# Deeper software pipelining of the projection, residual and normalisation tail, with earlier staging, a later final denominator inversion and an earlier transposed-token copy

A Trainium2 kernel in raw Bass, reviewed for correctness before it was run.

## The reference

~~~python
import numpy as np
import jax
import jax.numpy as jnp
def _softmax(x, axis=-1):
    return jax.nn.softmax(x, axis=axis)
def _gelu(x):
    return jax.nn.gelu(x, approximate=True)
def _silu(x):
    return jax.nn.silu(x)
def _sigmoid(x):
    return jax.nn.sigmoid(x)
def _layernorm(x, axis=-1, eps=1e-05):
    m = jnp.mean(x, axis=axis, keepdims=True)
    v = jnp.var(x, axis=axis, keepdims=True)
    return (x - m) / jnp.sqrt(v + eps)
def _scatter_add(tgt, idx, src, axis=0):
    return tgt.at[idx].add(src)
def _segment_sum(src, seg, n):
    return jax.ops.segment_sum(src, seg, n)
kernel_name = 'mk_seq_preln_d1_jaxref_r8_4fbdae'
def setup_inputs(seed: int=0):
    np.random.seed(seed)
    _w = jnp.asarray
    def _L0_attn_setup():
        import jax, jax.numpy as jnp
        import numpy as np
        DIM = 128
        NHEAD = 16
        HEAD_DIM = DIM // NHEAD
        def _rotate_half(t):
            h = t.shape[-1] // 2
            return jnp.concatenate([-t[..., h:], t[..., :h]], axis=-1)
        key = jax.random.key(seed)
        ks = jax.random.split(key, 5)
        B, N = (4, 256)
        return {'x': jax.random.normal(ks[0], (B, N, DIM), dtype=jnp.float32), 'qkv_w': jax.random.normal(ks[1], (3 * DIM, DIM), dtype=jnp.float32) * 0.02, 'qkv_b': jax.random.normal(ks[2], (3 * DIM,), dtype=jnp.float32) * 0.02, 'proj_w': jax.random.normal(ks[3], (DIM, DIM), dtype=jnp.float32) * 0.02, 'proj_b': jax.random.normal(ks[4], (DIM,), dtype=jnp.float32) * 0.02}
    _L0_attn_in = _L0_attn_setup()
    def _L0_ffn_setup():
        import jax, jax.numpy as jnp
        import numpy as np
        B, S, H, E = (2, 1024, 128, 8)
        SCALE = 0.5
        key = jax.random.key(seed)
        k1, k2 = jax.random.split(key)
        x = jax.random.normal(k1, (B, S, H), dtype=jnp.float32)
        gate_w = jax.random.normal(k2, (E, H), dtype=jnp.float32) * 0.02
        coeff = SCALE * (1.0 + 0.05 * jnp.arange(E, dtype=jnp.float32))
        expert_w = coeff[:, None, None] * jnp.eye(H, dtype=jnp.float32)
        return {'x': x, 'gate_w': gate_w, 'expert_w': expert_w}
    _L0_ffn_in = _L0_ffn_setup()
    _d = {'L0_attn_x': _L0_attn_in['x'], 'L0_attn_qkv_w': _L0_attn_in['qkv_w'], 'L0_attn_qkv_b': _L0_attn_in['qkv_b'], 'L0_attn_proj_w': _L0_attn_in['proj_w'], 'L0_attn_proj_b': _L0_attn_in['proj_b'], 'L0_ffn_gate_w': _L0_ffn_in['gate_w'], 'L0_ffn_expert_w': _L0_ffn_in['expert_w']}
    _x0 = _d['L0_attn_x']
    _d['L0_attn_x'] = jax.random.normal(jax.random.fold_in(jax.random.key(seed), 1), (4, 1024, 128), dtype=_x0.dtype)
    del _x0
    return _d
def reference(L0_attn_x, L0_attn_qkv_w, L0_attn_qkv_b, L0_attn_proj_w, L0_attn_proj_b, L0_ffn_gate_w, L0_ffn_expert_w):
    def _L0_attn_ref(x, qkv_w, qkv_b, proj_w, proj_b):
        import jax, jax.numpy as jnp
        import numpy as np
        DIM = 128
        NHEAD = 16
        HEAD_DIM = DIM // NHEAD
        def _rotate_half(t):
            h = t.shape[-1] // 2
            return jnp.concatenate([-t[..., h:], t[..., :h]], axis=-1)
        B, N, D = x.shape
        H, hd = (NHEAD, HEAD_DIM)
        qkv = x @ qkv_w.T + qkv_b
        qkv = jnp.transpose(qkv.reshape(B, N, 3, H, hd), (2, 0, 3, 1, 4))
        q, k, v = (qkv[0], qkv[1], qkv[2])
        inv_freq = 1.0 / 10000.0 ** (jnp.arange(0, hd, 2, dtype=x.dtype) / hd)
        pos = jnp.arange(N, dtype=x.dtype)
        freqs = pos[:, None] * inv_freq[None, :]
        emb = jnp.concatenate([freqs, freqs], axis=-1)
        cos = jnp.cos(emb)[None, None, None]
        sin = jnp.sin(emb)[None, None, None]
        q = q * cos + _rotate_half(q) * sin
        k = k * cos + _rotate_half(k) * sin
        scale = hd ** (-0.5)
        attn = jnp.einsum('abhqd,abhkd->abhqk', q, k) * scale
        attn = jax.nn.softmax(attn, axis=-1)
        out = jnp.einsum('abhqk,bhkd->abhqd', attn, v)
        out = jnp.swapaxes(out, 1, 2).reshape(B, N, D)
        out = out @ proj_w.T + proj_b
        return out
    def _L0_ffn_ref(x, gate_w, expert_w):
        import jax, jax.numpy as jnp
        import numpy as np
        B, S, H, E = (2, 1024, 128, 8)
        SCALE = 0.5
        scores = jnp.einsum('bsh,eh->bse', x, gate_w)
        chosen = jnp.argmax(scores, axis=-1)
        onehot = jax.nn.one_hot(chosen, gate_w.shape[0], dtype=x.dtype)
        expert_out = jnp.einsum('bsh,efh->bsef', x, expert_w)
        return x + jnp.einsum('bsef,bse->bsf', expert_out, onehot)
    x = L0_attn_x
    x = x + _L0_attn_ref(_layernorm(x, axis=-1), L0_attn_qkv_w, L0_attn_qkv_b, L0_attn_proj_w, L0_attn_proj_b)
    x = x + _L0_ffn_ref(_layernorm(x, axis=-1), L0_ffn_gate_w, L0_ffn_expert_w)
    return x
_drawn_inputs = setup_inputs
def setup_inputs(seed=0):
    import zlib
    import numpy as np
    out = dict(_drawn_inputs(seed))
    spreads = {}
    factors = {'L0_attn_qkv_w': 8.0, 'L0_attn_qkv_b': 8.0, 'L0_attn_proj_w': 8.0, 'L0_attn_proj_b': 2.721}
    for name, (base, spread) in spreads.items():
        noise = np.random.default_rng([zlib.crc32(name.encode()), seed]).standard_normal(out[name].shape)
        drawn = base * np.exp(spread * noise) if base else spread * noise
        out[name] = jnp.asarray(drawn.astype(out[name].dtype))
    for name, factor in factors.items():
        out[name] = (out[name] * factor).astype(out[name].dtype)
    return out
~~~

## The kernel before

This version passed the check below.

Parts that the change does not touch are left out, as marked.

~~~python
import concourse.bass as bass
from concourse import mybir
from contextlib import ExitStack
P = 128
B, N, D = 4, 1024, 128
H, HD = 16, 8
E = 8
TILES = B * N // P
TPB = N // P
HALF = 512
UT = HALF // P
HEADS = B * H
SCALE = float(HD) ** -0.5
EPS = 1e-5
OR = HD + 1
CG = 32
Q_PARTS = [0, 1, 2, 0, 1, 0]
K_PARTS = [0, 0, 0, 1, 1, 2]
SPLITS = 3
PAIR = 2
SROWS = len(Q_PARTS) * PAIR * HD
BLOCK_AT = [K_PARTS.index(s) * PAIR * HD for s in range(SPLITS)]
GROUPS_C = P // HD
HALF_R = HALF // GROUPS_C
BLOCK = N // GROUPS_C
QH = 4
QUADS = HEADS // QH
STEPS = 32
LAG_S = 12
LUMP = 2
S_OFF = STEPS + LAG_S
V_OFF = S_OFF + LUMP + 1
T_DEN = V_OFF + STEPS + 8
T_PROJ, T_ROOT, T_GATES = 12, 15, 20
T_MAX = STEPS + 3
SLOTS = 8
EV = E // 2
def layer_kernel(nc, x, qkv_w, qkv_b, proj_w, proj_b, gate_w, expert_w, ident_rot_c, cos_c, sin_c, rank_c, mine_c, out, parts, max_rows, heads_t, rden_t):
    f32, bf16 = mybir.dt.float32, mybir.dt.bfloat16
    ALU, ACT, AX = mybir.AluOpType, mybir.ActivationFunctionType, mybir.AxisListType
    ctx = ExitStack()
    with ctx:
        def sb(name, shape, dt=f32):
            return ctx.enter_context(nc.sbuf_tensor(name, shape, dt))
        def pb(name, shape, dt=f32):
            return ctx.enter_context(nc.psum_tensor(name, shape, dt))
        def sem(name):
            return ctx.enter_context(nc.semaphore(name))
# ... lines 49 to 136 left out
        s_sc, s_exp, s_pv, s_vr, s_o = sem("scores_in_psum"), sem("exp_done"), sem("lump_done"), sem("v_ring_filled"), sem("half_in_sbuf")
        s_den, s_rd, s_rdst = sem("den_loaded"), sem("den_inverted"), sem("rden_stored")
        s_xb = sem("x_biased")
        t_at = [sem("attn_staged_even"), sem("attn_staged_odd")]
        t_an, t_y_ps = sem("attn_normalised"), sem("proj_in_psum")
        t_x1, t_bn, t_mv, t_std, t_rstd, t_z = sem("x1_made"), sem("t_bn_stats"), sem("t_mean_var"), sem("t_std"), sem("t_rstd"), sem("z_made")
        t_zt_ps, t_zt_sb, t_g_ps = sem("z_t_in_psum"), sem("z_t_in_sbuf"), sem("gate_in_psum")
        t_hit, t_best, t_rnk, t_brnk, t_oh = sem("best_hit"), sem("best_score"), sem("ranked"), sem("best_rank"), sem("onehot_made")
# ... lines 145 to 150 left out
        def at(t, off, base, it):
            q, u = divmod(t - off, STEPS)
            if isinstance(base, int) and not 0 <= base + q < QUADS:
                return None, 0, 0, 0
            return base + q, q % 2, it + q // 2, u
        def turns(eng, turn, peel=1, between=()):
            turn(0, 0, 0, 2 * peel * STEPS)
            with eng.Fori(peel, QUADS // 2) as it:
                turn(it * 2, it, 0, 2 * STEPS)
            start = 0
            for step, work in between:
                turn(QUADS, QUADS // 2, start, step)
                work()
                start = step
            turn(QUADS, QUADS // 2, start, T_DEN + 1)
        def sums_at(rows, g):
            return rows.rearrange("c (j n) -> c j n", j=H)[:, bass.ds((g % (H // QH)) * QH, QH), bass.ds((g // (H // QH)) * BLOCK, BLOCK)]
        def need(eng, semaphore, count):
            if not isinstance(count, int) or count > 0:
                eng.wait_ge(semaphore, count)
        UNITS = TILES // UT
        LOADS = SPLITS * 2
        STATS = [(0, TPB), (TPB, TILES)]
        def units(eng, unit, peel=0):
            for n in range(2 * peel):
                unit(n, n % 2, 2)
# ... lines 177 to 182 left out
        def _(sp):
# ... lines 184 to 224 left out
            def load_sums(g, par, k):
                sums = sums_at(heads_t[:, HD, :], g)
                sp.wait_ge(s_ost[par], 16 * QH * (k + 1))
                sp.dma_start(den[:, par, :], sums).then_inc(s_den, 16)
            def store_inverted(g, par):
                sp.dma_start(sums_at(rden_t, g), rden[:, par, :]).then_inc(s_rdst, 16)
            def feed(g, par, k, last=False):
                later = not isinstance(g, int) or g > 1
                if not last:
                    if isinstance(g, int) and g == 0:
                        sp.wait_ge(s_qpad, 1)
                        load_stack(0, g + 1, q_in, s_qin)
                        load_stack(1, g + 1, k_mx[:, 1 - par, :, :], s_kmx[1 - par])
                    else:
# ... lines 239 to 242 left out
                        load_stack(1, g + 1, k_mx[:, 1 - par, :, :], s_kmx[1 - par])
                need(sp, s_sc, (g - 1) * STEPS)
                load_stack(0, g, q_sc[:, par, :, :], s_qsc[par])
                if later:
                    store_quad(g - 2, par)
                    load_sums(g - 2, par, k - 1)
                    sp.wait_ge(s_rd, g - 1)
                sp.wait_ge(s_mt_sb, g + 1)
                sp.dma_start(max_rows[par], ms_t[:, par, :]).then_inc(s_mdram, 16)
                sp.wait_ge(s_mdram, 16 * (g + 1))
                sp.dma_start(q_sc[SROWS:SROWS + PAIR * SPLITS, par, :, :].rearrange("r a n -> r (a n)"), max_rows[par].rearrange("(r c) q -> r (c q)", r=PAIR * SPLITS)).then_inc(s_mrow, 16)
                if later:
                    store_inverted(g - 2, par)
            for f in range(2):
                park(f)
            parked(2)
            sp.wait_ge(s_zeros, 1)
            load_stack(0, 0, q_in, s_qin)
            load_stack(1, 0, k_mx[:, 0, :, :], s_kmx[0])
            with sp.Fori(2, UNITS) as f:
                park(f)
            parked(UNITS)
            for g in range(2):
                feed(g, g, 0)
            with sp.Fori(1, QUADS // 2 - 1) as it:
                for g in range(2):
                    feed(it * 2 + g, g, it)
            for g in range(QUADS - 2, QUADS):
                feed(g, g % 2, QUADS // 2 - 1, g == QUADS - 1)
            def stage(n, g):
                tok = bass.ds(n * HALF, HALF)
                sp.dma_start(a_raw[:, g, :], heads_t[:, 0:HD, tok]).then_inc(t_at[g], 16)
                sp.dma_start(a_rden[:, g, :], rden_t[:, tok].rearrange("c (a n) -> c a n", a=1).broadcast_to((GROUPS_C, HD, HALF))).then_inc(t_at[g], 16)
            sp.wait_ge(s_rdst, 16 * (QUADS - 2))
            for n in range(2):
                stage(n, n)
            store_quad(QUADS - 2, 0)
            load_sums(QUADS - 2, 0, QUADS // 2 - 1)
            sp.wait_ge(s_rd, QUADS - 1)
            store_inverted(QUADS - 2, 0)
            store_quad(QUADS - 1, 1)
            load_sums(QUADS - 1, 1, QUADS // 2 - 1)
            sp.wait_ge(s_rd, QUADS)
            store_inverted(QUADS - 1, 1)
            sp.wait_ge(s_rdst, 16 * QUADS)
            def store(n, g, ahead):
                if ahead == 2:
                    sp.wait_ge(t_an, n + 1)
                    stage(n + 2, g)
                sp.wait_ge(t_out, n + 1)
                sp.dma_start(out_t[:, bass.ds(n * UT, UT), :], y_all[:, bass.ds(n * UT, UT), :]).then_inc(s_out, 16)
            units(sp, store)
            sp.wait_ge(s_out, 16 * UNITS)
        @block.gpsimd
        def _(pool):
            nc.gpsimd.memset(eps_c[:, :], EPS).then_inc(s_eps, 1)
            for qk in range(2):
                nc.gpsimd.memset(credit[:, qk:qk + 1], 0.0).then_inc(s_parts[qk], 16 * SPLITS)
            nc.gpsimd.memset(credit[:, 4:5], 0.0).then_inc(s_res, 2)
            nc.gpsimd.memset(zeros[:, :, :, :], 0.0)
            nc.gpsimd.memset(v_ring[:, :, :, :, :], 1.0)
            pool.wait_ge(s_wqkv, 48)
            nc.gpsimd.tensor_copy(ident_bf[:, :], ident).then_inc(s_idbf, 1)
            def residues(f, g, ahead):
                for qk in range(2):
                    pool.wait_ge(s_hi, f * 2 + qk + 1)
                    nc.gpsimd.tensor_tensor(res1[:, qk, :], rope[:, qk, :], split_sb[:, qk, 0, :], ALU.subtract).then_inc(s_res, 1)
                for qk in range(2):
                    pool.wait_ge(s_mid, f * 2 + qk + 1)
                    nc.gpsimd.tensor_tensor(split_sb[:, qk, 2, :], res1[:, qk, :], split_sb[:, qk, 1, :], ALU.subtract).then_inc(s_lo, 1)
            units(pool, residues)
            pool.wait_ge(s_v_sb, UNITS + 1)
            pool.wait_ge(s_rows, 48)
            pool.wait_ge(s_xn, UNITS)
            def values(g, p):
                need(pool, s_pv, (g - 1) * (STEPS // LUMP))
                nc.gpsimd.tensor_copy(v_ring[:, p, :, :, 0:HD], v_all[:, bass.ds((g // (H // QH)) * TPB, TPB), bass.ds((g % (H // QH)) * QH * HD, QH * HD)]
                                      .rearrange("p t (j d) -> p t j d", d=HD)).then_inc(s_vr, 1)
            def split_max(g, p):
                pool.wait_ge(s_neg, g + 1)
                need(pool, s_mt_ps, g - 1)
                high, middle, low = [msp[:, p, :, s, :, :] for s in range(SPLITS)]
                nc.gpsimd.tensor_tensor(high, mneg[:, p, :, :, :], zeros[:, :, :, :], ALU.subtract).then_inc(s_mh, 1)
                pool.wait_ge(s_mh, g + 1)
                nc.gpsimd.tensor_tensor(mres[:, p, :, :, :], mneg[:, p, :, :, :], high, ALU.subtract).then_inc(s_mr, 1)
# ... lines 328 to 332 left out
                for j in range(PAIR):
                    ins = nc.gpsimd.tensor_tensor(to[:, :, j, :], stack, mine[:, j:j + 1].rearrange("p (a b) -> p a b", a=1).broadcast_to((P, 2, N)), ALU.mult)
                return ins
            def quad(g, p, k, last=False):
                pool.wait_ge(s_kmx[p], 16 * LOADS * (k + 1))
                need(pool, s_sc, (g - 1) * STEPS)
                only_mine(k_sc[:, p, :, :, :], k_mx[:, p, :, :]).then_inc(s_kpad, 1)
                if not last:
                    pool.wait_ge(s_qin, 16 * LOADS * (g + 2))
                    need(pool, s_nat, g * STEPS * 2)
                    only_mine(q_mx[:, 1 - p, :, :, :], q_in[:, :, :]).then_inc(s_qpad, 1)
                values(g, p)
                split_max(g, p)
            nc.gpsimd.tensor_tensor(x_sb[:, :, :], x_sb[:, :, :], pb_row[:, :].rearrange("p (a d) -> p a d", a=1).broadcast_to((P, TILES, D)), ALU.add).then_inc(s_xb, 1)
            for p in range(2):
                quad(p, p, 0)
            with pool.Fori(1, QUADS // 2 - 1) as it:
                for p in range(2):
                    quad(it * 2 + p, p, it)
            for p in range(2):
                quad(QUADS - 2 + p, p, QUADS // 2 - 1, p == 1)
            def normalise(n, g):
                pool.wait_ge(t_at[g], 32 * ((n - g) // 2 + 1))
                nc.gpsimd.tensor_tensor(a_t[:, g, :], a_raw[:, g, :], a_rden[:, g, :], ALU.mult).then_inc(t_an, 1)
            def combine(n, g, ahead):
                need(pool, t_out, n - 1)
                for t in range(UT):
                    c = n * UT + t + 1
                    pool.wait_ge(t_selV, c)
                    pool.wait_ge(t_selA, c)
                    nc.gpsimd.tensor_tensor(sel[:, t % 2, 0:4, :], sel[:, t % 2, 0:4, :], sel[:, t % 2, 4:8, :], ALU.add).then_inc(t_s4, 1)
                    pool.wait_ge(t_s4, c)
                    nc.gpsimd.tensor_tensor(sel2[:, g, t, :, :], sel[:, t % 2, 0:2, :], sel[:, t % 2, 2:4, :], ALU.add).then_inc(t_s2, 1)
                    if t == 0 and ahead == 2:
                        normalise(n + 2, g)
            normalise(0, 0)
            normalise(1, 1)
            units(pool, combine, 1)
        @block.scalar
        def _(act):
            act.wait_ge(s_eps, 1)
            def roots(c):
                first, end = STATS[c]
                act.wait_ge(s_mv, end)
                nc.scalar.activation(std[:, first:end], mv[:, first:end, 1], ACT.Sqrt, bias=eps_c[:, :]).then_inc(s_std, 1)
            def xt_copy(f, g):
                act.wait_ge(s_xt_ps, f + 1)
                nc.scalar.activation(xn_t[:, g, :], ps_m[:, :], ACT.Copy).then_inc(s_xt_sb, 1)
            def high_middle(f, g, ahead):
                for qk in range(2):
                    act.wait_ge(s_rope, f * 2 + qk + 1)
                    act.wait_ge(s_parts[qk], 16 * SPLITS * (f + 1))
                    nc.scalar.activation(split_sb[:, qk, 0, :], rope[:, qk, :], ACT.Copy).then_inc(s_hi, 1)
                if ahead:
                    xt_copy(f + 1, 1 - g)
                for qk in range(2):
                    act.wait_ge(s_res, f * 2 + qk + 1 + 2)
                    nc.scalar.activation(split_sb[:, qk, 1, :], res1[:, qk, :], ACT.Copy).then_inc(s_mid, 1)
            roots(0)
            xt_copy(0, 0)
            roots(1)
            units(act, high_middle)
            act.wait_ge(s_tw_ps, 1)
            nc.scalar.activation(ew_t[:, :, :].rearrange("p e d -> p (e d)"), ps_s[0][:, :], ACT.Copy)
            nc.scalar.activation(pw_t[:, :], ps_s[1][:, 0:P], ACT.Copy)
            nc.scalar.activation(gw_t[:, :], ps_s[1][:, P:P + E], ACT.Copy).then_inc(s_tw_sb, 1)
            def turn(base, it, start, end):
                for t in range(start, end):
                    g, par, k, u = at(t, S_OFF, base, it)
                    if g is not None:
                        if u % LUMP == 0:
                            need(act, s_pv, g * (STEPS // LUMP) + u // LUMP - SLOTS // LUMP + 1)
                        act.wait_ge(s_sc, g * STEPS + u + 1)
                        nc.scalar.activation(prob[:, u % SLOTS, :, :].rearrange("p a q -> p (a q)"), ps_s[u % 2][:, :], ACT.Exp, scale=SCALE).then_inc(s_exp, 1)
                    g, par, k, u = at(t, T_MAX, base, it)
                    if g is not None and u == 0:
                        act.wait_ge(s_mt_ps, g + 1)
                        need(act, s_mdram, 16 * (g - 1))
                        nc.scalar.activation(ms_t[:, par, :], ps_mt, ACT.Copy).then_inc(s_mt_sb, 1)
                    g, par, k, u = at(t, V_OFF + 1, base, it)
                    if g is not None and u % (STEPS // 2) == STEPS // 2 - LUMP:
                        half = u // (STEPS // 2)
                        act.wait_ge(s_pv, (g * 2 + half + 1) * (STEPS // 2 // LUMP))
                        need(act, s_ost[par], 16 * QH * k)
                        nc.scalar.activation(o_sb[:, par, half, :], ps_o[:, :], ACT.Copy).then_inc(s_o, 1)
            def root(n, g):
                act.wait_ge(t_mv, n * UT + UT)
                nc.scalar.activation(stdt[:, g, :], mvt[:, g, :, 1], ACT.Sqrt, bias=eps_c[:, :]).then_inc(t_std, 1)
            def z_copy(n, g):
                act.wait_ge(t_zt_ps, n + 1)
                nc.scalar.activation(z_t[:, g, :], ps_m[:, :], ACT.Copy).then_inc(t_zt_sb, 1)
            def select(n, g, t):
                act.wait_ge(t_e_ps, n * UT + t + 1)
                act.wait_ge(t_oh, n + 1)
                need(act, t_s2, n * UT + t - 1)
                for e in range(EV, E):
                    ins = nc.scalar.activation(sel[:, t % 2, e, :], ps_s[t % 2][:, e * D:(e + 1) * D], ACT.Copy, scale=onehot[:, g, t, e:e + 1])
                ins.then_inc(t_selA, 1)
            def tail_unit(n, g, ahead):
                select(n, g, 0)
                select(n, g, 1)
                if ahead:
                    root(n + 1, 1 - g)
                select(n, g, 2)
                if ahead:
                    z_copy(n + 1, 1 - g)
                select(n, g, 3)
            turns(act, turn, 1, [(T_ROOT, lambda: root(0, 0)), (T_GATES, lambda: z_copy(0, 0))])
            units(act, tail_unit, 1)
        @block.vector
        def _(dve):
            nc.vector.memset(credit[:, 2:3], 0.0).then_inc(s_rc, 2)
            nc.vector.memset(credit[:, 3:4], 0.0).then_inc(s_v_sb, 1)
            nc.vector.memset(q_in[SROWS:P, :, :], 0.0)
            nc.vector.memset(q_sc[SROWS:P, :, :, :], 0.0)
            nc.vector.memset(k_mx[SROWS:P, :, :, :], 1.0).then_inc(s_zeros, 1)
            def statistics(c):
                first, end = STATS[c]
                dve.wait_ge((s_x0, s_x)[c], 16)
                with dve.Fori(first // UT, end // UT) as it:
                    for t in range(UT):
                        nc.vector.bn_stats(bn6[:, bass.ds(it * UT + t, 1), :].rearrange("p a s -> p (a s)"), x_sb[:, bass.ds(it * UT + t, 1), :].rearrange("p a d -> p (a d)")).then_inc(s_bn, 1)
                dve.wait_ge(s_bn, end)
                for t in range(first, end):
                    nc.vector.bn_aggr(mv[:, t, :], bn6[:, t, :]).then_inc(s_mv, 1)
                dve.wait_ge(s_std, c + 1)
                nc.vector.reciprocal(rstd[:, first:end], std[:, first:end]).then_inc(s_rstd, 1)
                dve.wait_ge(s_rstd, c + 1)
            def normalise(f, g):
                for t in range(UT):
                    c = f * UT + t
                    ins = nc.vector.tensor_scalar(xn[:, g, t, :], x_sb[:, bass.ds(c, 1), :].rearrange("p a d -> p (a d)"),
                                                  mv[:, bass.ds(c, 1), 0:1].rearrange("p a s -> p (a s)"), rstd[:, bass.ds(c, 1)], ALU.subtract, ALU.mult)
                ins.then_inc(s_xn, 1)
            def rotate(f, g, ahead):
                if ahead:
                    normalise(f + 1, 1 - g)
                for qk in range(2):
                    n = f * 2 + qk
                    dve.wait_ge(s_qk_ps, n + 1)
                    for a, table in ((0, cos_t), (1, sin_t)):
                        to = rc[:, qk, a, :] if qk else rc[:, qk, a, :].rearrange("p (c r) -> p r c", r=HALF_R)
                        src, tab = ps_s[qk][:, a * HALF:(a + 1) * HALF], table[:, g * HALF:(g + 1) * HALF]
                        if not qk:
                            src, tab = src.rearrange("p (r c) -> p r c", r=HALF_R), tab.rearrange("p (r c) -> p r c", r=HALF_R)
                        ins = nc.vector.scalar_tensor_tensor(to, src, b_qk[:, a, qk:qk + 1], tab, ALU.add, ALU.mult)
# ... lines 479 to 492 left out
            dve.wait_ge(s_const, 48)
            units(dve, rotate)
            dve.wait_ge(s_rows, 48)
            dve.wait_ge(s_qin, 16 * LOADS)
            for j in range(PAIR):
                ins = nc.vector.tensor_scalar(q_mx[:, 0, :, j, :], q_in[:, :, :], mine[:, j:j + 1], None, ALU.mult)
            ins.then_inc(s_qpad, 1)
            def invert(g, par):
                dve.wait_ge(s_den, 16 * (g + 1))
                need(dve, s_rdst, 16 * (g - 1))
                nc.vector.reciprocal(rden[:, par, :], den[:, par, :]).then_inc(s_rd, 1)
            def turn(base, it, start, end):
                for t in range(start, end):
                    g, par, k, u = at(t, 0, base, it)
                    if g is not None:
                        if u == 0:
                            need(dve, s_neg, g - 1)
                        pair, half, tile = u % 2, u // 2 % 2, u // 4
                        for j in range(2):
# ... lines 512 to 514 left out
                        if u == STEPS - 1:
                            dve.wait_ge(s_mx, (g + 1) * STEPS * 2)
                            need(dve, s_msp, g - 1)
                            nc.vector.tensor_reduce(mneg[:, par, :, :, :], mx[:, par, :, :, :, :], AX.X, ALU.max, negate=True).then_inc(s_neg, 1)
                    g, par, k, u = at(t, T_DEN, base, it)
                    if g is not None and u == 0 and not (isinstance(g, int) and g == QUADS - 1):
                        invert(g, par)
            def residual(n, g):
                dve.wait_ge(t_y_ps, n + 1)
                nc.vector.tensor_tensor(x1[:, g, :, :], ps_nat[0][:, :].rearrange("p (t d) -> p t d", t=UT), x_sb[:, bass.ds(n * UT, UT), :], ALU.add).then_inc(t_x1, 1)
                dve.wait_ge(t_x1, n + 1)
                for t in range(UT):
                    nc.vector.bn_stats(bn6t[:, g, t, :], x1[:, g, t, :]).then_inc(t_bn, 1)
# ... lines 528 to 533 left out
                nc.vector.reciprocal(rstdt[:, g, :], stdt[:, g, :]).then_inc(t_rstd, 1)
                dve.wait_ge(t_rstd, n + 1)
                for t in range(UT):
                    ins = nc.vector.tensor_scalar(z[:, g, t, :], x1[:, g, t, :], mvt[:, g, t, 0:1], rstdt[:, g, t:t + 1], ALU.subtract, ALU.mult)
                ins.then_inc(t_z, 1)
                dve.wait_ge(t_z, n + 1)
                nc.vector.tensor_tensor(x1z[:, g, :, :], x1[:, g, :, :], z[:, g, :, :], ALU.add).then_inc(t_x1z, 1)
            def choose(n, g):
                gate = ps_m[:, 0:UT * E].rearrange("p (t e) -> p t e", e=E)
                over = (P, UT, E)
                dve.wait_ge(t_g_ps, n + 1)
                nc.vector.tensor_reduce(best[:, g, :], gate, AX.X, ALU.max).then_inc(t_best, 1)
                dve.wait_ge(t_best, n + 1)
                nc.vector.tensor_tensor(hit[:, g, :, :], gate, best[:, g, :].rearrange("p (t a) -> p t a", a=1).broadcast_to(over), ALU.is_equal).then_inc(t_hit, 1)
                dve.wait_ge(t_hit, n + 1)
                nc.vector.tensor_tensor(rnk[:, g, :, :], hit[:, g, :, :], rank[:, :, :], ALU.mult).then_inc(t_rnk, 1)
                dve.wait_ge(t_rnk, n + 1)
                nc.vector.tensor_reduce(brnk[:, g, :], rnk[:, g, :, :], AX.X, ALU.max).then_inc(t_brnk, 1)
                dve.wait_ge(t_brnk, n + 1)
                nc.vector.tensor_tensor(onehot[:, g, :, :], rnk[:, g, :, :], brnk[:, g, :].rearrange("p (t a) -> p t a", a=1).broadcast_to(over), ALU.is_equal).then_inc(t_oh, 1)
            def select(n, g, t):
                dve.wait_ge(t_e_ps, n * UT + t + 1)
                dve.wait_ge(t_oh, n + 1)
                need(dve, t_s2, n * UT + t - 1)
                nc.vector.tensor_tensor(sel[:, t % 2, 0:EV, :], ps_s[t % 2][:, 0:EV * D].rearrange("p (e d) -> p e d", d=D),
                                        onehot[:, g, t, 0:EV].rearrange("p (e a) -> p e a", a=1).broadcast_to((P, EV, D)), ALU.mult).then_inc(t_selV, 1)
            def finish(n, g):
                dve.wait_ge(t_s2, n * UT + UT)
                nc.vector.tensor_tensor(sel2[:, g, :, 0, :], sel2[:, g, :, 0, :], sel2[:, g, :, 1, :], ALU.add).then_inc(t_s1, 1)
                dve.wait_ge(t_s1, n + 1)
                dve.wait_ge(t_x1z, n + 1)
                nc.vector.tensor_tensor(y_all[:, bass.ds(n * UT, UT), :], sel2[:, g, :, 0, :], x1z[:, g, :, :], ALU.add).then_inc(t_out, 1)
            def tail_unit(n, g, ahead):
                select(n, g, 0)
                if not isinstance(n, int) or n > 0:
                    finish(n - 1, 1 - g)
                if ahead:
                    residual(n + 1, 1 - g)
                select(n, g, 1)
                if ahead:
                    second_norm(n + 1, 1 - g)
                select(n, g, 2)
                select(n, g, 3)
                if ahead:
                    choose(n + 1, 1 - g)
            def first_unit():
                dve.wait_ge(s_xb, 1)
                residual(0, 0)
                second_norm(0, 0)
                choose(0, 0)
            turns(dve, turn, 2, [(T_PROJ, first_unit)])
            invert(QUADS - 1, 1)
            units(dve, tail_unit, 1)
            finish(UNITS - 1, 1)
        @block.tensor
        def _(pe):
            mm = nc.tensor.matmul
            pe.wait_ge(s_wqkv, 48)
            id_rot = ident_rot[:, :, :].rearrange("p a f -> p (a f)")
            for qk in range(2):
                mm(ps_nat[0][:, qk * 2 * P:(qk + 1) * 2 * P], w_nat[:, qk, :], id_rot, start=True, stop=True)
            mm(ps_nat[1][:, 0:P], w_nat[:, 2, :], ident, start=True, stop=True)
            for a in range(2):
                ins = mm(ps_nat[1][:, P + 2 * a:P + 2 * a + 2], ident_rot[:, a, :], b_cols[:, :], start=True, stop=True)
            ins.then_inc(s_wt_ps, 1)
            def tokens_t(f, g):
                pe.wait_ge(s_xn, f + 1)
                for t in range(UT):
                    ins = nc.tensor.transpose(ps_m[:, t * P:(t + 1) * P], xn[:, g, t, :], ident)
                ins.then_inc(s_xt_ps, 1)
            def project(f, g, ahead):
                pe.wait_ge(s_xt_sb, f + 1)
                for qk in range(2):
                    pe.wait_ge(s_rc, f * 2 + qk + 1)
                    for a in range(2):
                        ins = mm(ps_s[qk][:, a * HALF:(a + 1) * HALF], w_t[:, 2 * qk + a, :], xn_t[:, g, :], start=True, stop=True)
                    ins.then_inc(s_qk_ps, 1)
                    if ahead and qk == 0:
                        tokens_t(f + 1, 1 - g)
                pe.wait_ge(s_v_sb, f + 1)
                for t in range(UT):
                    ins = mm(ps_o[:, t * P:(t + 1) * P], xn_t[:, g, t * P:(t + 1) * P], w_t[:, 4, :], start=True, stop=True)
                ins.then_inc(s_v_ps, 1)
            tokens_t(0, 0)
            pe.wait_ge(s_wt_sb, 1)
            units(pe, project)
            pe.wait_ge(s_rc, 2 * UNITS + 2)
            pe.wait_ge(s_v_sb, UNITS + 1)
# ... lines 622 to 627 left out
            MAX_ROWS_AFTER = (T_MAX - STEPS) * 2 - 1
            q_by_c = q_sc[:, :, :, :].rearrange("p g a (u c r) -> p g a c u r", u=2, r=HALF_R)
            def turn(base, it, start, end):
                for t in range(start, end):
                    g, par, k, u = at(t, 0, base, it)
                    if g is not None:
                        pair, half, tile = u % 2, u // 2 % 2, u // 4
                        if u == 0:
                            pe.wait_ge(s_kmx[par], 16 * LOADS * (k + 1))
                            pe.wait_ge(s_qpad, g + 1)
                        for j in range(2):
                            n = u * 2 + j
                            before = n - 3 if n >= 3 else (-1, -3, -2)[n]
                            need(pe, s_mx, g * STEPS * 2 + before + 1)
                            if n == MAX_ROWS_AFTER + 3:
                                need(pe, s_mt_sb, g)
                            mm(banks_mx[n % 3][:, :], q_mx[:, par, pair, j, tile * P:(tile + 1) * P], k_mx[:, par, pair, half * HALF:(half + 1) * HALF],
                               start=True, stop=True).then_inc(s_nat, 1)
                    g, par, k, u = at(t, S_OFF, base, it)
                    if g is not None:
                        pair, tile, half = u % 2, u // 2 % TPB, u // (2 * TPB)
                        if u == 0:
                            pe.wait_ge(s_qsc[par], 16 * LOADS * (k + 1))
                            pe.wait_ge(s_kpad, g + 1)
                            pe.wait_ge(s_mrow, 16 * (g + 1))
                            if isinstance(g, int) and g == 0:
                                pe.wait_ge(s_tw_sb, 1)
                        need(pe, s_exp, g * STEPS + u - 1)
                        for j in range(2):
                            ins = mm(ps_s[u % 2][:, j * HALF:(j + 1) * HALF], k_sc[:, par, pair, j, tile * P:(tile + 1) * P],
                                     q_by_c[:, par, pair, half * 8:(half + 1) * 8, :, :], start=True, stop=True)
                        ins.then_inc(s_sc, 1)
                    g, par, k, u = at(t, V_OFF, base, it)
                    if g is not None and u % LUMP == 0:
                        half = u // (STEPS // 2)
                        if u == 0:
                            pe.wait_ge(s_vr, g + 1)
                        if u % (STEPS // 2) == 0:
                            need(pe, s_o, g * 2 + half)
                        pe.wait_ge(s_exp, g * STEPS + u + LUMP)
                        for n in range(0, LUMP, 2):
                            tile, slot = (u + n) // 2 % TPB, (u + n) % SLOTS
                            for j in range(QH):
                                ins = mm(ps_o[j * CG:(j + 1) * CG, :], v_ring[:, par, tile, j, :], prob[:, slot + j // 2, j % 2, :],
                                         start=tile == 0, stop=tile == TPB - 1)
                        ins.then_inc(s_pv, 1)
                    g, par, k, u = at(t, T_MAX, base, it)
                    if g is not None and u == 0:
                        pe.wait_ge(s_msp, g + 1)
                        if not (isinstance(g, int) and g == QUADS - 1):
                            pe.wait_ge(s_mx, (g + 1) * STEPS * 2 + MAX_ROWS_AFTER + 1)
                        nc.tensor.transpose(ps_mt, msp[:, par, :, :, :, :].rearrange("p j s a t -> p (j s a t)"), ident_bf[:, :]).then_inc(s_mt_ps, 1)
            def attn_proj(n, g):
                pe.wait_ge(t_an, n + 1)
                for t in range(UT):
                    ins = mm(ps_nat[0][:, t * P:(t + 1) * P], a_t[:, g, t * P:(t + 1) * P], pw_t[:, :], start=True, stop=True)
                ins.then_inc(t_y_ps, 1)
            def z_transpose(n, g):
                pe.wait_ge(t_z, n + 1)
                need(pe, t_oh, n)
                for t in range(UT):
                    ins = nc.tensor.transpose(ps_m[:, t * P:(t + 1) * P], z[:, g, t, :], ident)
                ins.then_inc(t_zt_ps, 1)
            def gates(n, g):
                pe.wait_ge(t_zt_sb, n + 1)
                for t in range(UT):
                    ins = mm(ps_m[:, t * E:(t + 1) * E], z_t[:, g, t * P:(t + 1) * P], gw_t[:, :], start=True, stop=True)
                ins.then_inc(t_g_ps, 1)
            def experts(n, g, t):
                need(pe, t_selV, n * UT + t - 1)
                need(pe, t_selA, n * UT + t - 1)
                for half in range(2):
                    ins = mm(ps_s[t % 2][:, half * HALF:(half + 1) * HALF], z_t[:, g, t * P:(t + 1) * P],
                             ew_t[:, half * 4:(half + 1) * 4, :].rearrange("p e d -> p (e d)"), start=True, stop=True)
                ins.then_inc(t_e_ps, 1)
            def tail_unit(n, g, ahead):
                if ahead:
                    attn_proj(n + 1, 1 - g)
                for t in range(UT - 1):
                    experts(n, g, t)
                if ahead:
                    z_transpose(n + 1, 1 - g)
                experts(n, g, UT - 1)
                if ahead:
                    gates(n + 1, 1 - g)
            def first_gates():
                z_transpose(0, 0)
                gates(0, 0)
            turns(pe, turn, 1, [(T_PROJ, lambda: attn_proj(0, 0)), (T_GATES, first_gates)])
            units(pe, tail_unit, 1)
_INS = ["L0_attn_x", "L0_attn_qkv_w", "L0_attn_qkv_b", "L0_attn_proj_w", "L0_attn_proj_b", "L0_ffn_gate_w", "L0_ffn_expert_w"]
def _constants():
    import numpy as np
    f = np.arange(P)
    id_rot = np.zeros((P, 2, P), np.float32)
    id_rot[f, 0, f] = 1.0
    low = f % HD < HD // 2
    id_rot[np.where(low, f + HD // 2, f - HD // 2), 1, f] = np.where(low, -1.0, 1.0)
    inv_freq = (np.float32(1.0) / np.float32(10000.0) ** (np.arange(0, HD, 2, dtype=np.float32) / np.float32(HD))).astype(np.float32)
    angle = np.arange(N, dtype=np.float32)[None, :] * inv_freq[f % (HD // 2)][:, None]
    rank = np.tile(np.arange(E, 0, -1, dtype=np.float32), (P, UT, 1))
    r = np.arange(SROWS + PAIR * SPLITS)
    whose = np.where(r < SROWS, r // HD % PAIR, (r - SROWS) // SPLITS)
    mine = np.zeros((P, PAIR), np.float32)
    mine[r, whose] = 1.0
    return {"ident_rot": id_rot, "cos": np.cos(angle, dtype=np.float32), "sin": np.sin(angle, dtype=np.float32), "rank": rank, "mine": mine}
def kernel(**inputs):
    import numpy as _np
    import concourse.bacc as _bacc
    from concourse import mybir as _mybir
    from concourse.bass_utils import run_bass_kernel_spmd as _run
    nc = _bacc.Bacc("TRN2", target_bir_lowering=False, num_devices=1)
    arrays, args = {}, []
    for name in _INS:
        arrays[f"in_{name}"] = _np.ascontiguousarray(inputs[name])
    for name, a in _constants().items():
        arrays[f"const_{name}"] = _np.ascontiguousarray(a)
    for name, a in arrays.items():
        args.append(nc.dram_tensor(name, a.shape, _mybir.dt.float32, kind="ExternalInput").ap())
    out = nc.dram_tensor("out_0", (B, N, D), _mybir.dt.float32, kind="ExternalOutput").ap()
    parts = nc.dram_tensor("parts", (2, SPLITS, D, B * N), _mybir.dt.bfloat16).ap()
    max_rows = nc.dram_tensor("max_rows", (2, QH * SPLITS * TPB, P), _mybir.dt.bfloat16).ap()
    heads_t = nc.dram_tensor("heads_t", (GROUPS_C, OR, B * N), _mybir.dt.float32).ap()
    rden_t = nc.dram_tensor("rden_t", (GROUPS_C, B * N), _mybir.dt.float32).ap()
# ... lines 752 to 755 left out
~~~

## The change

The tail now runs the attention projection, the residual with its statistics and the square root two units ahead, not one, so the vector, scalar and tensor engines find their inputs ready. Units 2 and 3 are staged from DRAM before the last quad is stored, and the inversion and store of the last quad's denominators move into unit 1, because only units 6 and 7 need them. In the first phase the scalar engine copies the next unit's transposed tokens before it makes the high parts. A wait on `t_x1` guards the projection's PSUM bank, which is now refilled earlier.

~~~diff
--- before.py
+++ after.py
@@ -279,20 +279,24 @@
             store_quad(QUADS - 2, 0)
             load_sums(QUADS - 2, 0, QUADS // 2 - 1)
             sp.wait_ge(s_rd, QUADS - 1)
             store_inverted(QUADS - 2, 0)
+            for n in range(2, 4):
+                sp.wait_ge(t_an, n - 1)
+                stage(n, n % 2)
             store_quad(QUADS - 1, 1)
             load_sums(QUADS - 1, 1, QUADS // 2 - 1)
-            sp.wait_ge(s_rd, QUADS)
-            store_inverted(QUADS - 1, 1)
-            sp.wait_ge(s_rdst, 16 * QUADS)
             def store(n, g, ahead):
-                if ahead == 2:
+                if isinstance(n, int) and n == 1:
+                    sp.wait_ge(s_rd, QUADS)
+                    store_inverted(QUADS - 1, 1)
+                    sp.wait_ge(s_rdst, 16 * QUADS)
+                if ahead == 2 and not (isinstance(n, int) and n < 2):
                     sp.wait_ge(t_an, n + 1)
                     stage(n + 2, g)
                 sp.wait_ge(t_out, n + 1)
                 sp.dma_start(out_t[:, bass.ds(n * UT, UT), :], y_all[:, bass.ds(n * UT, UT), :]).then_inc(s_out, 16)
-            units(sp, store)
+            units(sp, store, 1)
             sp.wait_ge(s_out, 16 * UNITS)
         @block.gpsimd
         def _(pool):
             nc.gpsimd.memset(eps_c[:, :], EPS).then_inc(s_eps, 1)
@@ -362,9 +366,9 @@
                     pool.wait_ge(t_selA, c)
                     nc.gpsimd.tensor_tensor(sel[:, t % 2, 0:4, :], sel[:, t % 2, 0:4, :], sel[:, t % 2, 4:8, :], ALU.add).then_inc(t_s4, 1)
                     pool.wait_ge(t_s4, c)
                     nc.gpsimd.tensor_tensor(sel2[:, g, t, :, :], sel[:, t % 2, 0:2, :], sel[:, t % 2, 2:4, :], ALU.add).then_inc(t_s2, 1)
-                    if t == 0 and ahead == 2:
+                    if t == 1 and ahead == 2:
                         normalise(n + 2, g)
             normalise(0, 0)
             normalise(1, 1)
             units(pool, combine, 1)
@@ -378,14 +382,14 @@
             def xt_copy(f, g):
                 act.wait_ge(s_xt_ps, f + 1)
                 nc.scalar.activation(xn_t[:, g, :], ps_m[:, :], ACT.Copy).then_inc(s_xt_sb, 1)
             def high_middle(f, g, ahead):
+                if ahead:
+                    xt_copy(f + 1, 1 - g)
                 for qk in range(2):
                     act.wait_ge(s_rope, f * 2 + qk + 1)
                     act.wait_ge(s_parts[qk], 16 * SPLITS * (f + 1))
                     nc.scalar.activation(split_sb[:, qk, 0, :], rope[:, qk, :], ACT.Copy).then_inc(s_hi, 1)
-                if ahead:
-                    xt_copy(f + 1, 1 - g)
                 for qk in range(2):
                     act.wait_ge(s_res, f * 2 + qk + 1 + 2)
                     nc.scalar.activation(split_sb[:, qk, 1, :], res1[:, qk, :], ACT.Copy).then_inc(s_mid, 1)
             roots(0)
@@ -428,17 +432,19 @@
                 for e in range(EV, E):
                     ins = nc.scalar.activation(sel[:, t % 2, e, :], ps_s[t % 2][:, e * D:(e + 1) * D], ACT.Copy, scale=onehot[:, g, t, e:e + 1])
                 ins.then_inc(t_selA, 1)
             def tail_unit(n, g, ahead):
-                select(n, g, 0)
-                select(n, g, 1)
-                if ahead:
-                    root(n + 1, 1 - g)
-                select(n, g, 2)
+                for t in range(UT - 1):
+                    select(n, g, t)
                 if ahead:
                     z_copy(n + 1, 1 - g)
-                select(n, g, 3)
-            turns(act, turn, 1, [(T_ROOT, lambda: root(0, 0)), (T_GATES, lambda: z_copy(0, 0))])
+                select(n, g, UT - 1)
+                if ahead == 2:
+                    root(n + 2, g)
+            def first_copy():
+                z_copy(0, 0)
+                root(1, 1)
+            turns(act, turn, 1, [(T_ROOT, lambda: root(0, 0)), (T_GATES, first_copy)])
             units(act, tail_unit, 1)
         @block.vector
         def _(dve):
             nc.vector.memset(credit[:, 2:3], 0.0).then_inc(s_rc, 2)
@@ -563,27 +569,29 @@
                 dve.wait_ge(t_s1, n + 1)
                 dve.wait_ge(t_x1z, n + 1)
                 nc.vector.tensor_tensor(y_all[:, bass.ds(n * UT, UT), :], sel2[:, g, :, 0, :], x1z[:, g, :, :], ALU.add).then_inc(t_out, 1)
             def tail_unit(n, g, ahead):
+                if isinstance(n, int) and n == 1:
+                    invert(QUADS - 1, 1)
                 select(n, g, 0)
                 if not isinstance(n, int) or n > 0:
                     finish(n - 1, 1 - g)
-                if ahead:
-                    residual(n + 1, 1 - g)
                 select(n, g, 1)
                 if ahead:
                     second_norm(n + 1, 1 - g)
                 select(n, g, 2)
+                if ahead == 2:
+                    residual(n + 2, g)
                 select(n, g, 3)
                 if ahead:
                     choose(n + 1, 1 - g)
             def first_unit():
                 dve.wait_ge(s_xb, 1)
                 residual(0, 0)
                 second_norm(0, 0)
                 choose(0, 0)
+                residual(1, 1)
             turns(dve, turn, 2, [(T_PROJ, first_unit)])
-            invert(QUADS - 1, 1)
             units(dve, tail_unit, 1)
             finish(UNITS - 1, 1)
         @block.tensor
         def _(pe):
@@ -678,8 +686,9 @@
                             pe.wait_ge(s_mx, (g + 1) * STEPS * 2 + MAX_ROWS_AFTER + 1)
                         nc.tensor.transpose(ps_mt, msp[:, par, :, :, :, :].rearrange("p j s a t -> p (j s a t)"), ident_bf[:, :]).then_inc(s_mt_ps, 1)
             def attn_proj(n, g):
                 pe.wait_ge(t_an, n + 1)
+                need(pe, t_x1, n)
                 for t in range(UT):
                     ins = mm(ps_nat[0][:, t * P:(t + 1) * P], a_t[:, g, t * P:(t + 1) * P], pw_t[:, :], start=True, stop=True)
                 ins.then_inc(t_y_ps, 1)
             def z_transpose(n, g):
@@ -700,20 +709,21 @@
                     ins = mm(ps_s[t % 2][:, half * HALF:(half + 1) * HALF], z_t[:, g, t * P:(t + 1) * P],
                              ew_t[:, half * 4:(half + 1) * 4, :].rearrange("p e d -> p (e d)"), start=True, stop=True)
                 ins.then_inc(t_e_ps, 1)
             def tail_unit(n, g, ahead):
-                if ahead:
-                    attn_proj(n + 1, 1 - g)
                 for t in range(UT - 1):
                     experts(n, g, t)
                 if ahead:
                     z_transpose(n + 1, 1 - g)
+                if ahead == 2:
+                    attn_proj(n + 2, g)
                 experts(n, g, UT - 1)
                 if ahead:
                     gates(n + 1, 1 - g)
             def first_gates():
                 z_transpose(0, 0)
                 gates(0, 0)
+                attn_proj(1, 1)
             turns(pe, turn, 1, [(T_PROJ, lambda: attn_proj(0, 0)), (T_GATES, first_gates)])
             units(pe, tail_unit, 1)
 _INS = ["L0_attn_x", "L0_attn_qkv_w", "L0_attn_qkv_b", "L0_attn_proj_w", "L0_attn_proj_b", "L0_ffn_gate_w", "L0_ffn_expert_w"]
 def _constants():
~~~

## The check

The check is the build for the chip, then a run in the instruction-level simulator with its race detector on. The run must end, and the outputs must be finite and agree with the reference within bounds. The ways it can end:

A. it passes
B. a data race: two accesses to the same memory (SBUF, PSUM or DRAM) that nothing orders, a PSUM bank conflict among them
C. a semaphore race: a wait that different increments can meet, or an increment or clear that is not ordered with a wait and can change what the wait sees
D. deadlock or hang: instructions wait on each other for ever, whether the build finds the cycle, the simulator stops, or the run times out
E. NaN or inf turns up in an output or on the way
F. wrong values: finite, but they differ from the reference by more than the check allows
G. a read of memory that was never written or still holds another tile's data, or an access out of bounds
H. the build refuses the kernel: no space, an operand or instruction that the hardware rules do not allow, or a check of the builder such as low-precision accumulation
I. the chip stops the program with an error

## The review, before the run

Sizes: UNITS = 8, QUADS = 16, UT = 4. The middle of `units` is not shown. From its uses, `ahead` is taken as 2 for n = 0..5, 1 for n = 6 and 0 for n = 7, with n = 0 and 1 plain integers under peel 1.

**Early staging in DRAM.** This place deserves the least trust. `sums_at` puts quad g at heads 4·(g%4) onward, each head spanning 256 columns. Unit n reads columns 512n to 512n+511, which are heads 2n and 2n+1.
- Units 2 and 3 need quads 1, 5, 9 and 13. `sp.wait_ge(s_rdst, 16 * (QUADS - 2))` covers their inverses, and the `s_ost` waits in `load_sums` cover their rows.
- Quads 14 and 15 write columns from 2048 up, so in-flight stores do not touch columns 1024 to 2047.
- Units 4 to 7 are staged from `store(2)` on, after `sp.wait_ge(s_rdst, 16 * QUADS)` in `store(1)`.
- `a_raw` and `a_rden` are refilled only after `sp.wait_ge(t_an, n - 1)`, that is 1 and 2 for units 2 and 3.
- `t_at[g]` reaches 64 only from the second stage of that parity.

**The moved inversion.** `invert(15)` opens DVE unit 1 and needs `s_den` at 256. SP issues `load_sums(15)` before `store(0)`, and nothing on that path waits for DVE unit 1. `store(0)` waits for `t_out` 1, which `finish(0)` gives later in the same DVE unit. `store(1)` then gets `s_rd` 16. There is no cycle.

**`ps_nat[0]`.** There is one bank for all projections. `attn_proj(n)` now has `need(pe, t_x1, n)`, and the add that reads unit n-1 raises `t_x1`. `attn_proj(1)` waits for 1 and `attn_proj(2)` for 2; `residual(0)` and `residual(1)` in `first_unit` provide these. The PSUM page's rule against two engines in one bank and quadrant is kept.

**Counts.** `attn_proj`, `residual` and `root` each run for 0 and 1 in the prologue and for 2 to 7 under `ahead == 2`, once per unit. `second_norm(n + 1)` needs `t_std` at n+2; `root(n + 1)` ran at the end of ACT unit n-1 or in `first_copy`.

**Cycles in the steady state.** PE stops at `attn_proj(n + 2)` for `t_an` n+3.
- Pool makes that at t == 1 of `combine(n)`, after `select(n, 1)` on both engines. Experts 0 to 2 are already issued by then.
- For n ≥ 2, `stage(n + 2)` needs `t_out` n, from `finish(n - 1)`, which precedes `select(n, 1)` on DVE.
- `z_transpose(n + 1)` needs `second_norm(n + 1)`, which precedes `residual(n + 2)` on DVE. Every chain runs backwards.

**Prologue.** PE runs `gates(0)` and then `attn_proj(1)`. ACT runs `z_copy(0)` before `root(1, 1)`. DVE runs `choose(0)` before `residual(1, 1)`. `t_an` 2 needs only `stage(1)`, issued next to `stage(0)`. `invert(14)` comes at step 23, after `first_unit`, and nothing in `first_unit` needs it.

**Buffers two deep.**
- `x1[g]` and `mvt[g]`: `residual(n + 2)` follows `second_norm(n)`, which waited for `root(n)`, and `choose(n)`, which waited on `t_best`, raised by DVE after the last read of `x1[g]`.
- `stdt[g]`: `root(n + 2)` waits on `t_mv` of statistics issued after `second_norm(n)`.
- - `x1z`: `finish(n - 1)` precedes `second_norm(n + 1)`, which waits on `t_z`, raised after that `finish`, before it rewrites the buffer.
- `z`: `choose(n - 1)` has already waited for gates issued after the matching transpose.
- `a_t[g]`: `normalise(n + 2)` follows `t_selV` 4n+2, hence experts issued after `attn_proj(n)`.

**First-phase copy.** `xt_copy(f + 1)` overwrites `xn_t[1-g]`, last read by the V matmuls of `project(f - 1)`. `s_xt_ps` f+2 comes from transposes later in the PE stream, and the Trainium skill's TensorE page says matmuls complete in program order. Those transposes need `normalise(f + 1)`, the first act of `rotate(f)`, and the first matmuls of `project(f)`; neither needs the high parts of unit f. Lines of `rotate` are hidden, but its reuse waits should concern the previous unit.

Arithmetic, shapes and dtypes are unchanged.

Chances: A 88%, B 4%, C 1%, D 4%, E 0.5%, F 1.5%, G 0.5%, H 0.4%, I 0.1%.

Forecast: A

## The result

The version passed the check.

## Which parts matter

Each of these was run through the same check:

- the change without its part at lines 283 to 294 (from `store_quad(QUADS - 1, 1)`) of the kernel before: deadlocked ("DeadlockException: Deadlock detected! / simulate(): machine quiescent with 16 timeline(s) still parked — deadlock: /   core 0 I-1826: parked on SemWait { wait: SyncWait { sync_type: semaphore, id: 177, ant_name: Some("experts_in_psum"), wait_mode: sem_ge_imm, wait_value: Some(4), wait_reg: None }, receive_overhead_ns: 4 }")
- the change without its part at lines 366 to 382 (from `if t == 0 and ahead == 2:`) of the kernel before: deadlocked ("DeadlockException: Deadlock detected! / simulate(): machine quiescent with 8 timeline(s) still parked — deadlock: /   core 0 I-2428: parked on SemWait { wait: SyncWait { sync_type: semaphore, id: 120, ant_name: Some("qk_in_psum"), wait_mode: sem_ge_reg, wait_value: None, wait_reg: Some("DVE_tmp_2425") }, receive_overhead_ns: 7 }")
- the change without its part at lines 386 to 567 (from `if ahead:`) of the kernel before: failed with a data race ("RaceCondition: Single-core race (core 0) / WRITE(xn_t) without proper synchronization with prior op READ(xn_t) which is PE instruction #23, but this WRITE is only synchronized with PE instructions through #17. / Prior Instruction I-4044 :  PE Matmult out=[dt.float32@ps_s0_set+512:[[1024, 128], [1, 512]]] in=[dt.float32@xn_t_set+512:[[1024, 128], [1, 512]], dt.float32@w_t_set+128:[[640, 128], [1, 128]]] start_tensor_calc=True stop_tensor_calc=True tile_size=(128, 128) tile_position=(0, 0)  update:S[qk_in_psum]++1")

## Why

As far as the printed code shows, the version holds because no moved step waits for work that waits for that step, the reused buffers keep their waits, and each step moved within the pipeline runs once per unit.

**Staging and the last inversion.** Units 2 and 3 read quads 1, 5, 9 and 13. `sp.wait_ge(s_rdst, 16 * (QUADS - 2))` covers their inverses. Quads 14 and 15 write other columns. Units 4 to 7 wait for `sp.wait_ge(s_rdst, 16 * QUADS)` in `store(1)`.

The run without the SP part shows that the deeper tail with the late `invert(QUADS - 1, 1)` needs the new SP order. Code order there is as follows.
- ACT reaches `select(0, 3)` after `z_copy(1)` and waits for `t_e_ps` 4, which is 0·4+3+1 and the value printed.
- PE issues `experts(0, 3)` after `attn_proj(2)`, which waits for `t_an` 3.
- Pool makes that in `normalise(2)`, which waits for `t_at[0]` 64.
- SP stages unit 2 inside `store(0)`, behind the old `sp.wait_ge(s_rd, QUADS)`.
- DVE inverts quad 15 at the head of unit 1, behind `residual(2)` in unit 0. That waits for `t_y_ps` 3 from the same `attn_proj(2)`.

So SP waits for DVE, DVE for PE, PE for Pool and Pool for SP. Only the `t_e_ps` wait is printed, without its engine; that it is the wait of ACT, and the rest, is read from the code. The new loop `for n in range(2, 4):` breaks the cycle.

**The moved token copy.** The other two runs cut the move of `xt_copy` in half, and that decides both.
- Without the part from line 366, neither copy remains in `high_middle`. Only `xt_copy(0, 0)` runs, so `s_xt_sb` stops at 1. PE stops at `project(1)`, whose wait needs 2. DVE reaches `rotate` of unit 1 and waits for `s_qk_ps`, the `qk_in_psum` of the message.
- Without the part from line 386, both copies remain. The first raises `s_xt_sb` and frees `project(1)`. The second rewrites `xn_t[:, 1, :]`, the slot at +512.

Counting PE instructions from one gives 5 for the weights, 4 in `tokens_t(0)`, 2 matmuls, 4 in `tokens_t(1)`, 2 matmuls and 4 for V. That makes 21. Number 23 is then the second matmul of `project(1)`, with `w_t` at +128 and `ps_s0` at +512 as printed. Number 17 ends the q and k matmuls of `project(0)`, which the second copy follows through `s_rope`.

With one copy, the read of that slot two units earlier is over, because the transposes behind `s_xt_ps` follow it on PE.

**`ps_nat[0]`.** `need(pe, t_x1, n)` orders the refill after the add that reads the bank. By reading, it is not the only guard. `z_transpose(n + 1)` stands just before `attn_proj(n + 2)` and waits for `t_z`, which follows the same add. Putting the projection ahead of that transpose without the new wait would leave the bank to less direct orderings, such as the `t_selV` wait in `experts(n, 2)`, which DVE raises after the same add (not run).

**Pool and PE order.** `normalise(n + 2)` at `t == 1` needs experts 0 and 1, both ahead of `attn_proj(n + 2)`. At `t == 3` it would need `experts(n, UT - 1)`, which stands behind that projection, and the two would deadlock (not run).

**Not settled.** No run isolates `t == 1`, the new `t_x1` wait, the moved square root or the moved residual. By reading, `t == 0` would also run. The two half-move runs stop in the first phase and never test the tail parts that were left out with them.

## On a chip

Every run shown is in the simulator, so neither the speed gained nor behaviour under the chip's own timing is shown. The PSUM page of the Trainium skill says a collision on one bank and quadrant raises an error and spoils data, so on a chip the reuse of `ps_nat[0]` rests on the semaphore waits that put it after the add, `t_x1` and `t_z` among them.

## The review in hindsight

The forecast was right. What decided it was following `t_an`, `t_at`, `t_out` and `s_rd` around the four engines with numbers, and the finding that `load_sums(15)` and stages 2 and 3 come before anything that needs DVE unit 1. The run without the SP part confirms that this was a place where a cycle could close. The review gave the early staging its least trust, though for the order of its DRAM accesses rather than for a cycle.

There is one omission, not an error. Under `ps_nat[0]` the review names `need(pe, t_x1, n)` alone, and that wait does order the refill. The `t_z` wait in `z_transpose`, ahead of each moved projection, already follows the same add, so by reading the new wait looks redundant.

It also checked the ordering of `xt_copy` but did not write out that there is exactly one copy per unit. Two of the runs show that this count was a condition to state. The assumed `ahead` values and the hidden lines of `rotate` were marked as assumptions.

## What to carry to other kernels

When a step is moved within a pipeline, count it once per unit: here no copy gave a deadlock, and two copies gave a race on the buffer that the first had just released. When a wait and its producer both move on different engines, follow the whole ring of engines, since one half without the other can close a cycle. When a run leaves a part out, see where it stops first, because a failure in an early phase tests nothing of the later parts left out with it.
